# A change to a kernel

A Trainium2 kernel in raw Bass. Each change is traced through the code before it is run; then its result is given, and at the end why.

## The inputs

The reference program's inputs, by name, type and shape:

~~~text
x: float32 [8, 64, 256]
ctx_1024: float32 [8, 1601, 256]
L0_xattn_Wq: float32 [256, 256]
L0_xattn_bq: float32 [256]
L0_xattn_Wk: float32 [256, 256]
L0_xattn_bk: float32 [256]
L0_xattn_Wv: float32 [256, 256]
L0_xattn_bv: float32 [256]
L0_xattn_Wo: float32 [256, 256]
L0_xattn_bo: float32 [256]
L0_attn_Wq: float32 [256, 256]
L0_attn_bq: float32 [256]
L0_attn_Wl: float32 [256, 64]
L0_attn_bl: float32 [64]
L0_attn_Wk: float32 [64, 256]
L0_attn_bk: float32 [256]
L0_attn_Wv: float32 [64, 256]
L0_attn_bv: float32 [256]
L0_attn_Wo: float32 [256, 256]
L0_attn_bo: float32 [256]
L0_ffn_gate_w: bfloat16 [32, 256]
L0_ffn_bias: float32 [32]
L0_ffn_W1: bfloat16 [32, 256, 128]
L0_ffn_W3: bfloat16 [32, 256, 128]
L0_ffn_W2: bfloat16 [32, 128, 256]
L0_ffn_sw1: bfloat16 [128, 256]
L0_ffn_sw3: bfloat16 [128, 256]
L0_ffn_sw2: bfloat16 [256, 128]
L1_xattn_Wq: float32 [256, 256]
L1_xattn_Wkv: float32 [256, 32]
L1_xattn_Wo: float32 [256, 256]
L1_attn_Wqkv: float32 [768, 256]
L1_attn_bqkv: float32 [768]
L1_attn_Wout: float32 [256, 256]
L1_attn_bout: float32 [256]
L1_attn_gamma: float32 [256]
L1_attn_beta: float32 [256]
L1_ffn_Wg: float32 [256, 8]
L1_ffn_bg: float32 [8]
L1_ffn_W1: float32 [8, 256, 1024]
L1_ffn_b1: float32 [8, 1024]
L1_ffn_W2: float32 [8, 1024, 256]
L1_ffn_b2: float32 [8, 256]
~~~

## The kernel

This version passes the check below. Parts that the changes do not touch are left out, as marked.

~~~python
import concourse.bass as bass
from concourse import mybir
from contextlib import ExitStack
F32 = mybir.dt.float32
BF16 = mybir.dt.bfloat16
F16 = mybir.dt.float16
U32 = mybir.dt.uint32
I32 = mybir.dt.int32
ALU = mybir.AluOpType
ACT = mybir.ActivationFunctionType
AX = mybir.AxisListType
P = 128
NB, T, D = 8, 64, 256
TOK = NB * T
TT = TOK // P
C = D // P
H, HD = 16, 16
SCALE = HD ** -0.5
NEG = -3.0e38
EPS = 1e-5
S = 1601
KT_N = -(-S // P)
SP = KT_N * P
K_LAST = S - (KT_N - 1) * P
NPART = 6
KQ = NPART * HD
KQ2 = KQ + 2
NH, HS = 2 * NB, 7
REM0 = 3 * 512
REM = S - REM0
REM_AT = REM + REM % 2
CH = 13
E0, E0T, I0, K0, CAP = 32, 33, 128, 4, 256
E1, DH = 8, 1024
XS = 64.0
MORE = TOK // P - 1
NBLK = E1 + MORE
HC = DH // P
WSLOTS = 4
W_COLS = {"0x": 0, "0a": 4 * D, "1x": 6 * D + 64, "1a": 8 * D + 96, "g": 12 * D + 96}
W_TOTAL = 12 * D + 96 + E1
BC = {n: 2 * i for i, n in enumerate(["0x_q", "0x_k", "0x_v", "0a_q", "0a_k", "0a_v", "1a_q", "1a_k", "1a_v"])}
BC_L = 18
BR = {n: D * i for i, n in enumerate(["0x_o", "0a_o", "1a_o", "gamma", "beta"])}
BR_E, BR_G, BR_TOTAL = 5 * D, 5 * D + E0, 5 * D + E0 + E1
CF = {"ident": 0, "vmask": 128, "iota": 132, "blk": 260, "power": 276}
CF_TOTAL = 280
CB = {"ident": 0, "mask": 128, "upper": 640, "ones": 768}
CB_TOTAL = 896
def build(nc, a, out, scratch_x, scratch_y, scratch_g):
    with ExitStack() as ctx:
        def sb(name, shape, dt=F32):
            return ctx.enter_context(nc.sbuf_tensor(name, shape, dt))
        def sem(name):
            return ctx.enter_context(nc.semaphore(name))
        cf = sb("const_f32", [P, CF_TOTAL])
        cb = sb("const_bf16", [P, CB_TOTAL], BF16)
        wall = sb("attn_weights", [P, C, W_TOTAL])
        wkv_sb = sb("context_kv_weights", [P, C, 32])
        wkv_l = sb("latent_kv_weights", [64, 2 * D])
        bcol = sb("bias_columns", [P, 20])
        brow = sb("bias_rows", [P, BR_TOTAL])
# ... lines 63 to 79 left out
        HALF = C * DH
# ... lines 81 to 89 left out
        def r2(n, dt=F32):
            at = used[0]
            used[0] += n
            assert used[0] <= 15344
            ap = R2[:, at:at + n]
            return ap if dt == F32 else ap.bitcast(dt)
# ... lines 96 to 109 left out
        rs = [r2(16).rearrange("p (j x) -> p j x", j=8) for _ in range(2)]
        bkm = r2(C * 4).rearrange("p (m v) -> p m v", m=C)
        assert used[0] <= 13000
        un = r2(TT * D).rearrange("p (t n) -> p t n", t=TT)
        used[0] = 0
        qf = r2(TT * D).rearrange("p (a n) -> p a n", n=HD)
        q_r1 = r2(TT * D).rearrange("p (a n) -> p a n", n=HD)
        Qs = r2(TT * H * KQ // 2, BF16).rearrange("p (a n) -> p a n", n=KQ)
        QT = r2(TT * H * P // 2, BF16).rearrange("p (b h q) -> p b h q", b=NB, h=H)
        NP_ = 4
        probs = [r2(1024) for _ in range(NP_)]
        mp = [r2(16).rearrange("p (q c) -> p q c", c=4) for _ in range(2)]
        nm = [r2(4) for _ in range(2)]
        NM = [r2(4, BF16).rearrange("p (q c) -> p q c", c=2) for _ in range(2)]
        oT = [r2(128) for _ in range(2)]
        rc = [r2(4) for _ in range(2)]
        yn = [r2(P).rearrange("p (r c d) -> p r c d", r=2, c=4) for _ in range(2)]
        used[0] = 0
        xp = [r2(C * TOK // 2, F16).rearrange("p (c t) -> p c t", c=C) for _ in range(2)]
        w0 = [r2(768 // 2, BF16) for _ in range(4)]
        sa = [r2(TOK) for _ in range(2)]
        tb = r2(TOK)
        t2 = [r2(TOK) for _ in range(2)]
        hr = [r2(TOK) for _ in range(2)]
        hp = [[r2(TOK // 2, BF16) for _ in range(3)] for _ in range(4)]
        gT = r2(TOK)
        gb = [r2(TOK) for _ in range(4)]
        g_sc = r2(TT * E0).rearrange("p (t e) -> p t e", e=E0)
        g_sb = r2(TT * E0).rearrange("p (t e) -> p t e", e=E0)
        g_v8 = r2(TT * 8).rearrange("p (t e) -> p t e", e=8)
        g_i8 = r2(TT * 8, U32).rearrange("p (t e) -> p t e", e=8)
# ... lines 141 to 168 left out
        ps = ctx.enter_context(nc.psum_tensor("ps", [P, 8, 512], F32))
        def bank(i, n=512):
            return ps[:, i, 0:n]
        ident = cf[:, 0:128]
        vmask = cf[:, CF["vmask"]:CF["vmask"] + 4]
        iota = cf[:, CF["iota"]:CF["iota"] + 128]
# ... lines 175 to 178 left out
        def w(key, at, n):
            o = W_COLS[key] + at
            return lambda c, lo=0, k=n: wall[:, c, o + lo:o + lo + k]
        def chunks_by(u):
            return min(CH * NH, CH + 3 * (u + 1), 20 + -(-CH * (u + 1) // HS))
        QUERY_TURNS = {(0, s_): (1 + s_ // 2, s_ % 2) for s_ in range(2 * TT - 2)}
        def key_tiles(s):
            return [k for k in (2 * s, 2 * s + 1) if k < KT_N]
        def sems(prefix, names):
            return {n: sem(f"{prefix}_{n}") for n in names.split()}
        const_in = sem("const_in")
# ... lines 190 to 202 left out
        ATT = "ln xt_ps xt bk q_ps k_ps v_ps lat_ps lat qe ke ve v0 xb sc z ex pt_ps pt pv y yt_ps yt o_ps x"
        PER_STAGE = {"ln": TT, "xt_ps": 2, "xt": 2, "bk": 1, "q_ps": 2, "k_ps": 2, "v_ps": NB, "lat_ps": 0, "lat": 0,
                     "qe": 2, "ke": 8, "ve": 4, "v0": 1, "xb": 1, "sc": TT, "z": TT, "ex": TT, "pt_ps": TT, "pt": 2 * TT,
                     "pv": TT, "y": TT, "yt_ps": 2, "yt": 2, "o_ps": TT, "x": TT}
        att = sems("attn", ATT)
        st = {n: {**att, "stage": i} for i, n in enumerate(("0x", "0a", "1a"))}
        BANKS = {"0x": dict(xt=3, lat=7, q=5, k=3, v=(7, 5), sc=(3,), pt=5, vo=(7,), yt=3, out=(5, 6, 7, 3)),
                 "1a": dict(xt=0, q=2, k=4, v=(6, 7), sc=(0, 2), pt=4, vo=(6, 7), yt=0, out=(2, 3, 4, 5))}
        BANKS["0a"] = BANKS["0x"]
        for n in st:
            st[n]["banks"] = BANKS[n]
        CONTEXT = {("0x", 2): [("project", 0)], ("0x", 3): [("turn", 0), ("project", 1)], ("0x", 4): [("keys", 0)],
                   ("0x", 5): [("turn", 1), ("project", 2)], ("0x", 6): [("keys", 1)], ("0x", 7): [("turn", 2), ("project", 3)],
                   ("0x", 8): [("keys", 2)], ("0x", 9): [("turn", 3)], ("0x", 10): [("keys", 3), ("project", 4)],
                   ("0x", 11): [("turn", 4), ("project", 5)], ("0a", 1): [("keys", 4), ("turn", 5)], ("0a", 2): [("project", 6)],
                   ("0a", 3): [("keys", 5)], ("0a", 4): [("turn", 6)], ("0a", 5): [("project", 7)], ("0a", 6): [("keys", 6)],
                   ("0a", 7): [("turn", 7)], ("0a", 9): [("keys", 7)]}
        def base(s, name):
            return s["stage"] * PER_STAGE[name] if "stage" in s else 0
        mq = sems("mq", "neg ln xt_ps xt q_ps qhi qf qs qdup qt_ps qt qt_b a_ps a_max nm row_ps row s_ps exp pv o o_ps y y_ps yt out_ps x")
        m0 = sems("m0", "ln xt_ps xt x_hi x_lo log_ps sig mask pos_ps gate gt_ps gt up_a up_b silu t g r hi mid lo down x gates_out")
        gb_in = [sem(f"gb_in{i}") for i in range(4)]
        w0_in = [sem(f"w0_in{i}") for i in range(4)]
        m1 = sems("m1", "zero zeroed ln xt_ps xt log_ps mask pos_ps slot sent h_ps act y_ps y back out xg_ps xgt")
        w1_in = [sem(f"w1_in{i}") for i in range(WSLOTS)]
        w2_in = [sem(f"w2_in{i}") for i in range(WSLOTS)]
        bias_in = sem("bias_in")
        more_bias_in = sem("more_bias_in")
        stored = sem("stored")
        XG = [(0, 1), (1, 5), (5, NBLK)]
        xg_in = [sem(f"xg_in{i}") for i in range(len(XG))]
        out_done = sem("out_done")
        def link(eng, chain, ins):
            chain[1] += 1
            ins.then_inc(chain[0], 1)
            eng.wait_ge(chain[0], chain[1])
        def bc(ap, shape):
            return ap.to_broadcast(shape)
        CFG = {"0x": (True, "0x_q", "0x_k", "0x_v", "0x_o", srcT),
# ... lines 242 to 245 left out
        def _(sp):
            sp.dma_start(x[:], a["x"].rearrange("(t p) n -> p t n", p=P)).then_inc(x_in, 16)
            sp.dma_start(cf[:], a["cf"]).then_inc(const_in, 16)
            sp.dma_start(cb[:], a["cb"]).then_inc(const_in, 16)
            sp.dma_start(wkv_sb[:], a["wkv"].rearrange("(c p) n -> p c n", p=P)).then_inc(wkv_in, 16)
# ... lines 251 to 258 left out
            sp.dma_start(scratch_x.rearrange("(j p) n -> p j n", p=P),
                         bc(zero_f[:].unsqueeze(1), [P, NBLK, D])).then_inc(m1["zeroed"], 16)
            sp.wait_ge(kv["proj"], NB)
            sp.wait_ge(m0["ln"], TT)
            for n in range(4):
                sp.dma_start(w0[n], a["moe0"][n]).then_inc(w0_in[n], 16)
# ... lines 265 to 274 left out
            def expert(j):
                return j if j < E1 else sp.value_load(f_bi[0:1, j - E1:j - E1 + 1], min_val=0, max_val=E1 - 1)
            def load_w1(j):
                sp.dma_start(w1_s[j % WSLOTS], w1_v[bass.ds(expert(j), 1)].rearrange("e p c n -> p (e c) n")).then_inc(w1_in[j % WSLOTS], 16)
            def load_w2(j):
                sp.dma_start(w2_s[j % WSLOTS], w2_v[bass.ds(expert(j), 1)].rearrange("e p k n -> p (e k) n")).then_inc(w2_in[j % WSLOTS], 16)
            def store(lo_, hi_):
                sp.wait_ge(m1["y"], hi_)
                sp.dma_start(scratch_y[lo_ * P:hi_ * P, :].rearrange("(j p) n -> p j n", p=P), y_f[:, lo_:hi_, :]).then_inc(stored, 16)
# ... lines 284 to 288 left out
            load_w1(2)
            sp.wait_ge(mq["pv"], NH * HS)
            sp.dma_start(b1_s[:, 0:E1, :], a["b1"]).then_inc(bias_in, 16)
            sp.dma_start(b2_s[:, 0:E1, :].rearrange("p j n -> p (j n)"), a["b2row"].partition_broadcast(P)).then_inc(bias_in, 16)
# ... lines 293 to 300 left out
            for j in range(WSLOTS, NBLK):
                sp.wait_ge(m1["h_ps"], 2 * (j - WSLOTS + 1))
                load_w1(j)
                sp.wait_ge(m1["y_ps"], j - WSLOTS + 1)
                load_w2(j)
                if j == 7:
# ... lines 307 to 314 left out
        def _(pool):
            def lk(ins):
                link(pool, pool_chain, ins)
# ... lines 318 to 343 left out
            def root(lo_=0, hi_=TT):
                roots[0] += 1
                pool.wait_ge(var_ready, roots[0])
                lk(pool.tensor_scalar(rstd[:, lo_:hi_], mv[:, lo_:hi_, 1:2], EPS, None, ALU.add))
                pool.tensor_tensor(rstd[:, lo_:hi_], rstd[:, lo_:hi_], cf[:, CF["power"]:CF["power"] + hi_ - lo_].unsqueeze(2), ALU.pow).then_inc(rstd_ready, 1)
            def add_bias(n):
                s = st[n]
                src_x = xn if n == "1a" else x
                o = BR[n + "_o"]
                pool.wait_ge(s["ln"], base(s, "ln") + TT)
                pool.tensor_tensor(xb[:], src_x[:], bc(brow[:, o:o + D].unsqueeze(1), [P, TT, D]),
                                   ALU.add).then_inc(s["xb"], 1)
# ... lines 356 to 366 left out
            root()
            pool.wait_ge(m0["ln"], TT)
            for n in range(E0T):
                pool.wait_ge(m0["hi"], n + 1)
# ... lines 371 to 374 left out
            root(1, TT)
            for t in range(TT):
                a_ = slice(t * H, (t + 1) * H)
                Qg = Qs[:, a_, :].rearrange("p a (g d) -> p a g d", d=HD)
                pool.wait_ge(mq["qf" if t else "qhi"], t + 1)
                if t:
                    lk(pool.tensor_tensor(q_r1[:, a_, :], qf[:, a_, :], Qg[:, :, 0], ALU.subtract))
                    pool.tensor_copy(Qg[:, :, 1], Qg[:, :, 0])
                    lk(pool.tensor_copy(Qg[:, :, 2], q_r1[:, a_, :]))
                    pool.tensor_tensor(Qg[:, :, 4], q_r1[:, a_, :], Qg[:, :, 2], ALU.subtract)
                    pool.tensor_copy(Qg[:, :, 3], Qg[:, :, 0])
                else:
                    pool.tensor_copy(Qg[:, :, 3], Qg[:, :, 0])
                    pool.wait_ge(mq["qs"], 1)
                pool.tensor_copy(Qg[:, :, 5], Qg[:, :, 2]).then_inc(mq["qdup"], 1)
            for g in range(1, NH):
                pool.wait_ge(mq["neg"], g)
                if g >= 2:
                    pool.wait_ge(mq["row_ps"], g - 1)
                lk(pool.tensor_copy(NM[g % 2][:, :, 0], nm[g % 2]))
                pool.tensor_tensor(NM[g % 2][:, :, 1], nm[g % 2], NM[g % 2][:, :, 0], ALU.subtract).then_inc(mq["nm"], 1)
            pool.wait_ge(mq["x"], TT)
            lk(pool.memset(v_sm, 0.0))
            pool.memset(v_sm[0:64, :, :, 32:33], 1.0).then_inc(st["1a"]["v0"], 1)
            pool.memset(v_sm[64:128, :, :, 33:34], 1.0).then_inc(st["1a"]["v0"], 1)
            pool.wait_ge(st["1a"]["v0"], 4)
            root()
            add_bias("1a")
            root()
            root()
            pool.wait_ge(m1["ln"], TT)
            pool.wait_ge(m1["zeroed"], 16)
            pool.wait_ge(m1["slot"], 2)
            for t in range(TT):
                pool.indirect_dma_start(
                    out=scratch_x[:, :], out_offset=bass.IndirectOffsetOnAxis(ap=f_si[:, t:t + 1], axis=0),
                    in_=xn[:, t, :], in_offset=None).then_inc(m1["sent"], 16)
# ... lines 412 to 418 left out
        def _(act):
# ... lines 420 to 426 left out
            def kv_projected(b):
                act.wait_ge(kv["proj"], b + 1)
                if b >= 2:
                    act.wait_ge(kv["turned"], b - 1)
                act.activation(kvT_sb[b % 2][0:96, :], ps[0:96, 0, :], ACT.Copy)
                act.activation(kvT_sb[b % 2][96:128, 0:P], ps[96:128, 0, 0:P], ACT.Copy).then_inc(kv["turn_sb"], 2)
            def kv_turned(b):
                act.wait_ge(kv["turned"], b + 1)
                if b >= 2:
                    act.wait_ge(kv["dup"], b - 1)
                src = ps[:, 0, :].rearrange("p (u g n) -> p g u n", u=4, g=4)
                act.activation(kvs[b % 2][:, 0:12, :].rearrange("p (g u) n -> p g u n", g=3), src[:, 0:3], ACT.Copy)
                act.activation(kvs[b % 2][:, 12, :], src[:, 3, 0], ACT.Copy).then_inc(kv["raw"], 1)
            def keys_turned(b):
                act.wait_ge(kv["keys_ps"], b + 1)
                act.activation(kT[0:KQ2, b, :], ps[0:KQ2, 1:3, :].rearrange("p b n -> p (b n)").bitcast(BF16)[:, 0:SP], ACT.Copy).then_inc(kv["keys"], 1)
            def context(n, i):
                for what, b in CONTEXT.get((n, i), ()):
                    if what == "project":
                        kv_projected(b)
                    elif what == "turn":
                        kv_turned(b)
                    else:
                        keys_turned(b)
            def turned_x(s, at):
                act.wait_ge(s["xt_ps"], base(s, "xt_ps") + 1)
                act.activation(xnT[:, 0, :], bank(at), ACT.Copy).then_inc(s["xt"], 1)
            def attn_steps(n):
                masked, qb, kb, vb, ob, src = CFG[n]
# ... lines 456 to 464 left out
                for m in range(C):
                    act.wait_ge(s["q_ps"], base(s, "q_ps") + m + 1)
                    act.activation(q_T[:, m, :], bank(at["q"] + m), ACT.Identity,
                                   bias=bcol[:, BC[qb] + m:BC[qb] + m + 1]).then_inc(s["qe"], 1)
# ... lines 469 to 473 left out
                for v in range(4):
                    act.activation(k_Tm[:, 1, v, :], bank(at["k"] + 1), ACT.Identity, bias=bkm[:, 1, v:v + 1],
                                   scale=vmask[:, v:v + 1]).then_inc(s["ke"], 1)
                yield
                act.wait_ge(s["v_ps"], base(s, "v_ps") + 4)
                if n != "0a":
                    act.wait_ge(s["v0"], 2 if s["stage"] == 0 else 4)
                for xh in range(2):
                    act.activation(v_sm[64 * xh:64 * xh + 64, 0:4, :, 16 * xh:16 * xh + 16],
                                   ps[64 * xh:64 * xh + 64, at["v"][0], :].rearrange("p (b j d) -> p b j d", b=4, j=8),
                                   ACT.Copy).then_inc(s["ve"], 1)
                yield
                for i in range(TT + 2):
# ... lines 487 to 489 left out
                    if 1 <= i <= TT:
                        t = i - 1
                        act.wait_ge(s["pt_ps"], base(s, "pt_ps") + t + 1)
                        if t >= 2:
                            act.wait_ge(s["pv"], base(s, "pv") + t - 1)
                        act.activation(pT[t % 2][:, 0:4, :], bank(at["pt"]).rearrange("p (j q) -> p j q", j=4), ACT.Copy).then_inc(s["pt"], 1)
                    yield
                for c in range(C):
                    act.wait_ge(s["yt_ps"], base(s, "yt_ps") + c + 1)
                    act.activation(yT[:, c, :], bank(at["yt"] + c), ACT.Identity,
                                   bias=bcol[:, BC[vb] + c:BC[vb] + c + 1]).then_inc(s["yt"], 1)
                yield
                yield
            def attn(n):
                for i, _ in enumerate(attn_steps(n)):
                    context(n, i)
            attn("0x")
            attn("0a")
            turned_x(m0, 5)
            act.wait_ge(m0["xt"], 2)
            act.activation(xp[0], xnT[:], ACT.Copy, scale=XS).then_inc(m0["x_hi"], 1)
            act.wait_ge(m0["log_ps"], 1)
            act.activation(g_sc, bank(4, TT * E0).rearrange("p (t e) -> p t e", e=E0), ACT.Exp, scale=-1.0 / XS).then_inc(m0["sig"], 1)
            def mid(n):
                act.wait_ge(m0["r"], n + 1)
                act.activation(hp[n % 4][1], hr[n % 2], ACT.Copy).then_inc(m0["mid"], 1)
            for n in range(E0T):
                act.wait_ge(m0["up_a"], n + 1)
# ... lines 518 to 520 left out
                if n == 0:
                    act.wait_ge(m0["gt_ps"], 1)
                    act.activation(gT[0:E0, :], ps[0:E0, 5, :], ACT.Copy).then_inc(m0["gt"], 1)
                if n >= 1:
                    mid(n - 1)
                act.wait_ge(m0["g"], n + 1)
                if n >= 4:
                    act.wait_ge(m0["down"], n - 3)
                act.activation(hp[n % 4][0], t2[n % 2], ACT.Copy).then_inc(m0["hi"], 1)
            mid(E0T - 1)
            act.wait_ge(mq["xt_ps"], 1)
            act.activation(xnT[:, :, 0:P], ps[:, 6, 0:256].rearrange("p (c q) -> p c q", c=C), ACT.Copy).then_inc(mq["xt"], 1)
            def scaled_queries(t):
                act.wait_ge(mq["q_ps"], t + 1)
                q_ps = bank((7, 6, 7, 0)[t], D).rearrange("p (h d) -> p h d", h=H)
                if t == 0:
                    act.mul(Qs[:, 0:H, 0:HD], q_ps, SCALE).then_inc(mq["qhi"], 1)
                    act.wait_ge(mq["qhi"], 1)
                    act.activation(Qs[:, 0:H, HD:2 * HD], Qs[:, 0:H, 0:HD], ACT.Copy).then_inc(mq["qf"], 1)
                    return
                act.mul(qf[:, t * H:(t + 1) * H, :], q_ps, SCALE)
                act.mul(Qs[:, t * H:(t + 1) * H, 0:HD], q_ps, SCALE).then_inc(mq["qf"], 1)
            def queries_turned(t, h8, at):
                act.wait_ge(mq["qt_ps"], 2 * t + h8 + 1)
                act.activation(QT[0:KQ, 2 * t:2 * t + 2, 8 * h8:8 * h8 + 8, :].rearrange("p b h q -> p h b q"),
                               ps[0:KQ, at, :].bitcast(BF16).rearrange("p (h b q) -> p h b q", h=8, b=2), ACT.Copy).then_inc(mq["qt"], 1)
            scaled_queries(0)
            for c in range(C):
                act.wait_ge(mq["xt_ps"], 2 + c)
                act.activation(xnT[:, c, P:TOK], bank(c, TOK - P), ACT.Copy).then_inc(mq["xt"], 1)
            act.wait_ge(mq["qt_ps"], 1)
            act.activation(QT[0:KQ, 0:2, 0:4, :].rearrange("p b h q -> p h b q"),
                           ps[0:KQ, 2, 0:256].bitcast(BF16).rearrange("p (h b q) -> p h b q", h=4, b=2), ACT.Copy).then_inc(mq["qt"], 1)
            queries_turned(0, 1, 3)
            for t in range(1, TT):
                scaled_queries(t)
            act.activation(exp_warm[:], xnT[:, 0, 0:1], ACT.Exp)
            def row(g):
                act.wait_ge(mq["row_ps"], g + 1)
                act.activation(QT[KQ:KQ2, g // 2, 8 * (g % 2):8 * (g % 2) + 8, :],
                               ps[KQ:KQ2, 6, :].rearrange("p (h q) -> p h q", h=8), ACT.Copy).then_inc(mq["row"], 1)
            def sums_out(g):
                act.wait_ge(mq["pv"], HS * (g + 1))
                if g >= 2:
                    act.wait_ge(mq["o_ps"], g - 1)
                act.activation(oT[g % 2], bank(7, P), ACT.Copy).then_inc(mq["o"], 1)
            def y_out(b):
                act.wait_ge(mq["y_ps"], b + 1)
                act.activation(yT[:, :, b * T:(b + 1) * T], ps[:, 6, 256:384].rearrange("p (x q) -> p x q", x=2), ACT.Copy).then_inc(mq["yt"], 1)
            row(0)
            for g in range(NH):
                for s_ in range(HS):
                    u = g * HS + s_
                    n_keys = len(key_tiles(s_))
                    act.wait_ge(mq["s_ps"], u + 1)
                    if u >= NP_:
                        act.wait_ge(mq["pv"], u - NP_ + 1)
                    pr = 2 * (u % 2)
                    act.activation(probs[u % NP_][:, 0:512 * n_keys],
                                   ps[:, pr:pr + n_keys, :].rearrange("p b n -> p (b n)"), ACT.Exp).then_inc(mq["exp"], 1)
                    if s_ == 0 and g >= 1:
                        sums_out(g - 1)
                    if (g, s_ - 1) in QUERY_TURNS:
                        queries_turned(*QUERY_TURNS[g, s_ - 1], 6)
                    if s_ == 4 and g >= 2 and g % 2 == 0:
                        y_out(g // 2 - 1)
                    if s_ == 5 and g + 1 < NH:
                        row(g + 1)
            sums_out(NH - 1)
            y_out(NB - 1)
            attn("1a")
            turned_x(m1, 0)
            act.wait_ge(m1["zero"], 1)
            act.activation(gelu_warm[:], zero_f[:, 0:1], ACT.Gelu)
            act.wait_ge(m1["sent"], 16 * TT)
            for i, (lo_, hi_) in enumerate(XG):
                act.dma_start(xg[:, lo_:hi_, :], scratch_x[lo_ * P:hi_ * P, :].rearrange("(j p) n -> p j n", p=P)).then_inc(xg_in[i], 16)
            act.wait_ge(bias_in, 32)
            for j in range(NBLK):
                if j == E1:
                    act.wait_ge(more_bias_in, 32 * MORE)
                if j >= 2:
                    act.wait_ge(m1["y_ps"], j - 1)
                for hh in range(2):
                    act.wait_ge(m1["h_ps"], 2 * j + hh + 1)
# ... lines 606 to 610 left out
        def _(dve):
            def lk(ins):
                link(dve, dve_chain, ins)
            variances = [0]
            def measure(src, lo_=0, hi_=TT):
                for t in range(lo_, hi_):
                    ins = dve.bn_stats(stats[:, t, :], src[:, t, :])
                lk(ins)
                for t in range(lo_, hi_):
                    ins = dve.bn_aggr(mv[:, t, :], stats[:, t, :])
                variances[0] += 1
                ins.then_inc(var_ready, 1)
                return variances[0]
            def scale(src, dst, done, n, lo_=0, hi_=TT):
                dve.wait_ge(rstd_ready, n)
                for t in range(lo_, hi_):
                    ins = dve.tensor_scalar(dst[:, t, :], src[:, t, :], mv[:, t, 0:1], rstd[:, t, :], ALU.subtract, ALU.mult)
                    if done is not None:
                        ins.then_inc(done, 1)
                if done is None:
                    lk(ins)
            def normalise(src, dst, done):
                scale(src, dst, done, measure(src))
            def turned_x(s, at):
                dve.wait_ge(s["xt_ps"], base(s, "xt_ps") + 2)
                dve.tensor_copy(xnT[:, 1, :], bank(at + 1)).then_inc(s["xt"], 1)
            def attn(n):
                masked, qb, kb, vb, ob, src = CFG[n]
# ... lines 639 to 651 left out
                for v in range(4):
                    dve.tensor_scalar(k_Tm[:, 0, v, :], bank(at["k"]), bcol[:, BC[kb]:BC[kb] + 1], vmask[:, v:v + 1],
                                      ALU.add, ALU.mult).then_inc(s["ke"], 1)
                dve.wait_ge(s["v_ps"], base(s, "v_ps") + 8)
                if n != "0a":
# ... lines 657 to 660 left out
                for i in range(TT + 2):
                    if i < TT:
# ... lines 663 to 668 left out
                        dve.tensor_tensor(z[i % 2].rearrange("p (h k) -> p h k", k=T), sc,
                                          bc(mx[i % 2].unsqueeze(2), [P, 16, T]), ALU.subtract).then_inc(s["z"], 1)
                    if 1 <= i <= TT:
                        t = i - 1
                        dve.wait_ge(s["pt_ps"], base(s, "pt_ps") + t + 1)
                        if t >= 2:
                            dve.wait_ge(s["pv"], base(s, "pv") + t - 1)
                        dve.tensor_copy(pT[t % 2][:, 4:8, :], bank(at["pt"] + 1).rearrange("p (j q) -> p j q", j=4)).then_inc(s["pt"], 1)
                    if i >= 2:
                        t = i - 2
                        o = bank(at["vo"][t % len(at["vo"])], 272).rearrange("p (j n) -> p j n", n=34)
                        dve.wait_ge(s["pv"], base(s, "pv") + t + 1)
                        lk(dve.reciprocal(rs[t % 2], o[:, :, 32:34]))
                        dve.tensor_tensor(y_sm[:, t, :].rearrange("p (j x d) -> p j x d", j=8, x=2),
# ... lines 683 to 699 left out
            def after_stage(s):
                dve.wait_ge(s["x"], base(s, "x") + TT)
# ... lines 702 to 707 left out
            dve.wait_ge(m0["x_hi"], 1)
            dve.scalar_tensor_tensor(out=xp[1], in0=xnT[:], scalar=XS, in1=xp[0], op0=ALU.mult, op1=ALU.subtract).then_inc(m0["x_lo"], 1)
            dve.wait_ge(m0["sig"], 1)
            lk(dve.tensor_scalar(g_sc, g_sc, 1.0, None, ALU.add))
# ... lines 712 to 732 left out
            dve.scalar_tensor_tensor(out=g_w, in0=ps[:, 4, 128:256].rearrange("p (t e) -> p t e", e=E0),
                                     scalar=float(CAP), in1=g_w, op0=ALU.is_lt, op1=ALU.mult).then_inc(m0["gate"], 1)
            def lo(n):
                dve.wait_ge(m0["mid"], n + 1)
                dve.tensor_tensor(hp[n % 4][2], hr[n % 2], hp[n % 4][1], ALU.subtract).then_inc(m0["lo"], 1)
            for n in range(E0T):
# ... lines 739 to 749 left out
                else:
                    if n >= 2:
                        dve.wait_ge(m0["r"], n - 1)
                    dve.wait_ge(gb_in[n % 4], 16 * (n // 4 + (n % 4 != 0)))
                    dve.tensor_tensor(t2[n % 2], gb[n % 4], tb, ALU.mult).then_inc(m0["g"], 1)
                if n >= 1:
                    lo(n - 1)
# ... lines 757 to 768 left out
            q_ps = bank(7, D).rearrange("p (h d) -> p h d", h=H)
            dve.wait_ge(mq["qhi"], 1)
            dve.scalar_tensor_tensor(Qg[:, :, 2], q_ps, SCALE, Qg[:, :, 0], ALU.mult, ALU.subtract).then_inc(mq["qs"], 1)
            lk(dve.scalar_tensor_tensor(q_r1[:, 0:H, :], q_ps, SCALE, Qg[:, :, 0], ALU.mult, ALU.subtract))
            dve.wait_ge(mq["qs"], 1)
            dve.tensor_tensor(Qg[:, :, 4], q_r1[:, 0:H, :], Qg[:, :, 2], ALU.subtract).then_inc(mq["qs"], 1)
            dve.wait_ge(mq["qt_ps"], 1)
            dve.tensor_copy(QT[0:KQ, 0:2, 4:8, :].rearrange("p b h q -> p h b q"),
                            ps[0:KQ, 6, 0:256].bitcast(BF16).rearrange("p (h b q) -> p h b q", h=4, b=2)).then_inc(mq["qt_b"], 1)
            def maxima(lo_, hi_):
                for n in range(lo_, hi_):
                    g, j = n // CH, n % CH
                    dve.wait_ge(mq["a_ps"], n + 1)
                    if j < CH - 1:
                        ins = dve.tensor_reduce(mp[g % 2][:, j // 3, j % 3:j % 3 + 1], bank(4 + n % 2), AX.X, ALU.max)
                    else:
                        ins = dve.tensor_reduce(mp[g % 2][:, :, 3], bank(4 + n % 2, 4 * REM_AT).rearrange("p (q k) -> p q k", q=4)[:, :, 0:REM],
                                                AX.X, ALU.max)
                    ins.then_inc(mq["a_max"], 1)
                    if j == CH - 1:
                        dve.wait_ge(mq["a_max"], CH * (g + 1))
                        if g >= 2:
                            dve.wait_ge(mq["nm"], g - 1)
                        neg = dve.tensor_reduce(nm[g % 2], mp[g % 2], AX.X, ALU.max, negate=True)
                        if g == 0:
                            lk(neg)
                            lk(dve.tensor_copy(NM[0][:, :, 0], nm[0]))
                            dve.tensor_tensor(NM[0][:, :, 1], nm[0], NM[0][:, :, 0], ALU.subtract).then_inc(mq["nm"], 1)
                        else:
                            neg.then_inc(mq["neg"], 1)
            def outputs(g):
                dve.wait_ge(mq["o_ps"], g + 1)
                o = ps[:, 6, 0:P].rearrange("p (c n) -> p c n", c=4)
                lk(dve.reciprocal(rc[g % 2], o[:, :, 16]))
                b, r = g // 2, g % 2
                if b >= 2:
                    dve.wait_ge(mq["y_ps"], b - 1)
                dve.tensor_tensor(yn[b % 2][:, r], o[:, :, 0:16], bc(rc[g % 2].unsqueeze(2), [P, 4, HD]), ALU.mult).then_inc(mq["y"], 1)
            def add_out(t):
                dve.wait_ge(mq["out_ps"], t + 1)
                dve.tensor_tensor(x[:, t, :], bank(4 + t % 2, D), x[:, t, :], ALU.add).then_inc(mq["x"], 1)
            maxima(0, chunks_by(-1))
            for u in range(NH * HS):
                maxima(chunks_by(u - 1), chunks_by(u))
                if u >= HS and u % HS == 2:
                    outputs(u // HS - 1)
            for t in range(TT - 1):
                add_out(t)
            outputs(NH - 1)
            add_out(TT - 1)
            after_stage(mq)
            attn("1a")
            after_stage(st["1a"])
            normalise(x, xn, m1["ln"])
            turned_x(m1, 0)
            dve.wait_ge(m1["log_ps"], 1)
            lk(dve.tensor_tensor(f_lg, bank(2, TT * 8).rearrange("p (t e) -> p t e", e=8),
                                 bc(brow[:, BR_G:BR_G + 8].unsqueeze(1), [P, TT, 8]), ALU.add))
            for t in range(TT):
                ins = dve.max(f_v8[:, t, :], f_lg[:, t, :])
            lk(ins)
            for t in range(TT):
                ins = dve.max_index(f_i8[:, t, :], f_v8[:, t, :], f_lg[:, t, :])
            lk(ins)
# ... lines 833 to 843 left out
            lk(dve.tensor_tensor(f_cmp, bc(f_c.unsqueeze(1), [P, 16, 8]), bc(cf[:, CF["blk"]:CF["blk"] + 16].unsqueeze(2), [P, 16, 8]), ALU.is_le))
# ... lines 845 to 856 left out
            def block_turned(j):
                dve.wait_ge(m1["xg_ps"], j + 1)
                if j >= 2:
                    dve.wait_ge(m1["h_ps"], 2 * (j - 1))
                dve.tensor_copy(xgT[j % 2], bank(0, D).rearrange("p (c n) -> p c n", c=C)).then_inc(m1["xgt"], 1)
# ... lines 862 to 864 left out
            for j in range(NBLK):
                if j + 2 < NBLK:
                    block_turned(j + 2)
                if j == E1:
                    dve.wait_ge(more_bias_in, 32 * MORE)
                dve.wait_ge(m1["y_ps"], j + 1)
                dve.tensor_tensor(y_f[:, j, :], bank(3 + j % 2, D), b2_s[:, j, :], ALU.add).then_inc(m1["y"], 1)
            dve.wait_ge(m1["back"], 16 * TT)
            dve.tensor_tensor(x[:], x[:], y_back, ALU.add).then_inc(m1["out"], 1)
        @block.tensor
        def _(pe):
            pe.wait_ge(const_in, 32)
            def keep_clock(n, at):
                for _ in range(n):
                    pe.matmul(bank(at), ident_b, mask_b, start=True, stop=True, skip_group_check=True)
# ... lines 880 to 892 left out
            def kv_turn(b):
                pe.wait_ge(kv["turn_sb"], 2 * (b + 1))
                for u in range(4):
                    r = P if u == 0 else 96
                    ins = pe.transpose(ps[:, 0, u * P:u * P + r], kvT_sb[b % 2][0:r, u * P:(u + 1) * P], ident[0:r, 0:r])
                ins.then_inc(kv["turned"], 1)
            def keys_turn(b):
                pe.wait_ge(kv["dup"], b + 1)
                if b >= 1:
                    pe.wait_ge(kv["keys"], b)
                for t in range(KT_N):
                    at = ps[0:KQ2, 1 + t // 8, :].bitcast(BF16)[:, (t % 8) * P:(t % 8 + 1) * P]
                    ins = pe.transpose(at, Ks[b % 2][:, t, 0:KQ2], ident_b)
                ins.then_inc(kv["keys_ps"], 1)
            def context(n, i):
                for what, b in CONTEXT.get((n, i), ()):
                    if what == "project":
                        kv_project(b)
                    elif what == "turn":
                        kv_turn(b)
                    else:
                        keys_turn(b)
            def turn_x(s, at, n_keep, keep_at):
                keep_clock(n_keep, keep_at)
                pe.wait_ge(s["ln"], base(s, "ln") + TT)
                for c in range(C):
                    for t in range(TT):
                        ins = pe.transpose(ps[:, at + c, t * P:(t + 1) * P], xn[:, t, c * P:(c + 1) * P], ident)
                    ins.then_inc(s["xt_ps"], 1)
            def mm2(dst, lhs, rhs):
                for c in range(C):
                    ins = pe.matmul(dst, lhs(c), rhs(c), start=(c == 0), stop=(c == C - 1))
                return ins
# ... lines 926 to 988 left out
                def turn_probs(t):
                    pe.wait_ge(s["ex"], base(s, "ex") + t + 1)
                    if t == 0:
                        pe.wait_ge(s["ve"], base(s, "ve") + 4)
                    else:
                        pe.wait_ge(s["pt"], base(s, "pt") + 2 * t)
                    zv = z[t % 2].rearrange("p (r m v k) -> p r m (v k)", r=2, m=2, v=4)
                    for j in range(8):
                        m, r, vp = j // 4, (j // 2) % 2, j % 2
                        ins = pe.transpose(ps[:, at["pt"] + j // 4, (j % 4) * P:(j % 4 + 1) * P],
                                           zv[:, r, m, vp * P:(vp + 1) * P], ident)
                    ins.then_inc(s["pt_ps"], 1)
                def values(t):
                    depth = len(at["vo"])
                    pe.wait_ge(s["pt"], base(s, "pt") + 2 * t + 2)
                    if t >= depth:
                        pe.wait_ge(s["y"], base(s, "y") + t - depth + 1)
                    for j in range(8):
                        for b2 in range(2):
                            ins = pe.matmul(ps[64 * b2:64 * b2 + 64, at["vo"][t % depth], j * 34:(j + 1) * 34],
                                            pT[t % 2][:, j, 64 * b2:64 * b2 + 64], v_sm[:, 2 * t + b2, j, :],
                                            start=True, stop=True, skip_group_check=True)
                    ins.then_inc(s["pv"], 1)
# ... lines 1012 to 1032 left out
            def attn(n):
                for i, _ in enumerate(attn_steps(n)):
                    context(n, i)
# ... lines 1036 to 1048 left out
            def up(n):
                wn = w0[n % 4]
                pe.wait_ge(w0_in[n % 4], 16 * (n // 4 + 1))
                if n >= 2:
                    pe.wait_ge(m0["t"], n - 1)
                for half, dst in ((0, n % 2), (1, 2 + n % 2)):
                    for c in range(C):
                        for k in range(2):
                            ins = pe.matmul(bank(dst), wn[:, c * 256 + half * 128:c * 256 + half * 128 + 128], xp[k][:, c, :],
                                            start=(c == 0 and k == 0), stop=(c == 1 and k == 1))
                    ins.then_inc(m0["up_a" if half == 0 else "up_b"], 1)
# ... lines 1060 to 1071 left out
            def down(n):
                pe.wait_ge(m0["lo"], n + 1)
                for t in range(TT):
                    for k in range(3):
                        ins = pe.matmul(ps[:, 6 + t // 2, (t % 2) * D:(t % 2) * D + D], hp[n % 4][k][:, t * P:(t + 1) * P],
                                        w0[n % 4][:, 512:768], start=(n == 0 and k == 0 and t % 2 == 0),
                                        stop=(n == E0T - 1 and k == 2), skip_group_check=True)
                ins.then_inc(m0["down"], 1)
# ... lines 1080 to 1089 left out
            keep_clock(14, 5)
            pe.wait_ge(mq["ln"], 1)
            pe.wait_ge(m0["x"], TT)
            for c in range(C):
                ins = pe.transpose(ps[:, 6, c * P:(c + 1) * P], xn[:, 0, c * P:(c + 1) * P], ident)
            ins.then_inc(mq["xt_ps"], 1)
            def queries(t):
                pe.wait_ge(mq["xt"], 3 if t else 1)
                if t == 1:
                    pe.wait_ge(mq["qt_b"], 1)
                mm2(bank((7, 6, 7, 0)[t], D), lambda c: xnT[:, c, t * P:(t + 1) * P], lambda c: wq(c)).then_inc(mq["q_ps"], 1)
            def turn_queries(t, h8, at):
                if t == 0:
                    pe.wait_ge(mq["qs"], 2)
                    pe.wait_ge(mq["qf"], 1)
                else:
                    pe.wait_ge(mq["qt"], 2 * t + h8)
                pe.wait_ge(mq["qdup"], t + 1)
                for i in range(8):
                    to, j = (6, i - 4) if (t, h8) == (0, 0) and i >= 4 else (at, i)
                    ins = pe.transpose(ps[0:KQ, to, :].bitcast(BF16)[:, j * P:(j + 1) * P], Qs[:, t * H + 8 * h8 + i, :], ident_b)
                ins.then_inc(mq["qt_ps"], 1)
            def maxima(lo_, hi_):
                for n in range(lo_, hi_):
                    g, j = n // CH, n % CH
                    b, r = g // 2, g % 2
                    if j == 0:
                        pe.wait_ge(mq["qt"], 2 * (b // 2) + r + 1)
                    if n == 6:
                        pe.wait_ge(mq["qt_b"], 1)
                    if n >= 2:
                        pe.wait_ge(mq["a_max"], n - 1)
                    at = 4 + n % 2
                    if j < CH - 1:
                        h, c = 8 * r + 2 * (j // 3), j % 3
                        for i in range(4):
                            ins = pe.matmul(ps[32 * i:32 * i + 32, at, :], QT[0:KQ, b, h + i // 2, 32 * (i % 2):32 * (i % 2) + 32],
                                            kT[0:KQ, b, 512 * c:512 * c + 512], start=True, stop=True, skip_group_check=True)
                    else:
                        for q in range(4):
                            for i in range(4):
                                h = 8 * r + 2 * q + i // 2
                                ins = pe.matmul(ps[32 * i:32 * i + 32, at, q * REM_AT:q * REM_AT + REM],
                                                QT[0:KQ, b, h, 32 * (i % 2):32 * (i % 2) + 32],
                                                kT[0:KQ, b, REM0:S], start=True, stop=True, skip_group_check=True)
                    ins.then_inc(mq["a_ps"], 1)
            def rows(g):
                pe.wait_ge(mq["nm"], g + 1)
                if g >= 1:
                    pe.wait_ge(mq["row"], g)
                if g >= 2:
                    pe.wait_ge(mq["y"], g - 1)
                if g >= 3:
                    pe.wait_ge(mq["yt"], (g - 1) // 2)
                for q in range(4):
                    ins = pe.matmul(ps[KQ:KQ2, 6, q * P:(q + 1) * P], NM[g % 2][:, q, :], ident_b, start=True, stop=True, skip_group_check=True)
                ins.then_inc(mq["row_ps"], 1)
            def scores(u):
                g, s_ = u // HS, u % HS
                b, r = g // 2, g % 2
                if s_ == 0:
                    pe.wait_ge(mq["row"], g + 1)
                if u >= 2:
                    pe.wait_ge(mq["exp"], u - 1)
                for i, k in enumerate(key_tiles(s_)):
                    for c in range(4):
                        ins = pe.matmul(ps[32 * c:32 * c + 32, 2 * (u % 2) + i, :], kT[0:KQ2, b, k * P + 32 * c:k * P + 32 * c + 32],
                                        QT[0:KQ2, b, 8 * r:8 * r + 8, :].rearrange("p h q -> p (h q)"), start=True, stop=True,
                                        skip_group_check=True)
                ins.then_inc(mq["s_ps"], 1)
            def values(u):
                g, s_ = u // HS, u % HS
                b = g // 2
                pe.wait_ge(mq["exp"], u + 1)
                if s_ == 0 and g >= 1:
                    pe.wait_ge(mq["o"], g)
                for i, k in enumerate(key_tiles(s_)):
                    rows_ = P if k < KT_N - 1 else K_LAST
                    for c in range(4):
                        ins = pe.matmul(ps[32 * c:32 * c + 32, 7, 0:P], v_ctx[0:rows_, b, k, :],
                                        probs[u % NP_][0:rows_, 512 * i + P * c:512 * i + P * (c + 1)], start=(k == 0), stop=(k == KT_N - 1),
                                        skip_group_check=True)
                ins.then_inc(mq["pv"], 1)
            def turn_out(g):
                pe.wait_ge(mq["o"], g + 1)
                pe.wait_ge(mq["row"], min(g + 2, NH))
                pe.wait_ge(mq["qt"], min(2 * TT, 2 + sum(at <= (g + 1, 1) for at in QUERY_TURNS)))
                pe.transpose(ps[:, 6, 0:P], oT[g % 2], ident).then_inc(mq["o_ps"], 1)
            def turn_y(b):
                pe.wait_ge(mq["y"], 2 * b + 2)
                pe.transpose(ps[:, 6, 256:384], yn[b % 2].rearrange("p r c d -> p (r c d)"), ident).then_inc(mq["y_ps"], 1)
            def project_out(t):
                pe.wait_ge(mq["yt"], 2 * t + 2)
                if t >= 2:
                    pe.wait_ge(mq["x"], t - 1)
                mm2(bank(4 + t % 2, D), lambda c: yT[:, c, t * P:(t + 1) * P], lambda c: wo(c)).then_inc(mq["out_ps"], 1)
            queries(0)
            pe.wait_ge(mq["ln"], TT)
            for c in range(C):
                for t in range(1, TT):
                    ins = pe.transpose(ps[:, c, (t - 1) * P:t * P], xn[:, t, c * P:(c + 1) * P], ident)
                ins.then_inc(mq["xt_ps"], 1)
            turn_queries(0, 0, 2)
            turn_queries(0, 1, 3)
# ... lines 1194 to 1197 left out
            maxima(2 * TT, chunks_by(-1))
            pe.wait_ge(mq["qf"], TT)
            keep_clock(7, 7)
            rows(0)
# ... lines 1202 to 1228 left out
            turn_x(m1, 0, 60, 6)
            pe.wait_ge(m1["xt"], 2)
            for t in range(TT):
                ins = mm2(ps[:, 2, t * 8:(t + 1) * 8], lambda c: xnT[:, c, t * P:(t + 1) * P], lambda c: wg(c))
# ... lines 1233 to 1243 left out
            def turn_block(j):
                for i, (lo_, _) in enumerate(XG):
                    if j == lo_:
                        pe.wait_ge(xg_in[i], 16)
                if j >= 1:
                    pe.wait_ge(m1["xgt"], j)
                for c in range(C):
                    ins = pe.transpose(ps[:, 0, c * P:(c + 1) * P], xg[:, j, c * P:(c + 1) * P], ident)
                ins.then_inc(m1["xg_ps"], 1)
            def up(j):
                pe.wait_ge(m1["xgt"], j + 1)
                pe.wait_ge(w1_in[j % WSLOTS], 16 * (j // WSLOTS + 1))
                for hh in range(2):
                    if j >= 2:
                        pe.wait_ge(m1["act"], 2 * (j - 2) + hh + 1)
                    for k in range(4 * hh, 4 * hh + 4):
                        ins = mm2(ps[:, (1, 6)[j % 2] + hh, (k % 4) * P:(k % 4 + 1) * P],
                                  lambda c: w1_s[j % WSLOTS][:, c, k * P:(k + 1) * P], lambda c: xgT[j % 2][:, c, :])
                    ins.then_inc(m1["h_ps"], 1)
            def down(j):
                pe.wait_ge(w2_in[j % WSLOTS], 16 * (j // WSLOTS + 1))
                if j >= 2:
                    pe.wait_ge(m1["y"], j - 1)
                for k in range(HC):
                    if k % 4 == 0:
                        pe.wait_ge(m1["act"], 2 * j + k // 4 + 1)
                    ins = pe.matmul(bank(3 + j % 2, D), hT[j % 2][:, k, :], w2_s[j % WSLOTS][:, k, :],
                                    start=(k == 0), stop=(k == HC - 1))
                ins.then_inc(m1["y_ps"], 1)
            turn_block(0)
            up(0)
# ... lines 1275 to 1281 left out
def kernel(**inputs):
# ... lines 1283 to 1287 left out
    def cols(b):
        return b.reshape(C, P).T
# ... lines 1290 to 1310 left out
    ar["gate"] = cc(g["L0_ffn_gate_w"].T)
    bf = ar["gate"].dtype
    w1 = _np.concatenate([g["L0_ffn_sw1"].T[None], g["L0_ffn_W1"]])
    w3 = _np.concatenate([g["L0_ffn_sw3"].T[None], g["L0_ffn_W3"]])
    w2 = _np.concatenate([g["L0_ffn_sw2"].T[None], g["L0_ffn_W2"]])
    ar["moe0"] = cc(_np.concatenate([w1[:, :P], w3[:, :P], w1[:, P:], w3[:, P:], w2], axis=2))
    ar["w1"], ar["w2"], ar["b2"] = (cc(g["L1_ffn_" + k]) for k in ("W1", "W2", "b2"))
    ar["b2row"] = ar["b2"].reshape(1, E1 * D)
    ar["b1"] = cc(g["L1_ffn_b1"].reshape(E1, HC, P).transpose(2, 0, 1))
    cf = _np.zeros((P, CF_TOTAL), _np.float32)
    cf[:, 0:128] = _np.eye(P)
    for v in range(4):
        cf[:, CF["vmask"] + v] = (_np.arange(P) // HD) % 4 == v
    cf[:, CF["iota"]:CF["iota"] + 128] = _np.arange(128)
    cf[:, CF["blk"]:CF["blk"] + 16] = _np.arange(16)
    cf[:, CF["power"]:] = -0.5
    ar["cf"] = cf
    cb = _np.zeros((P, CB_TOTAL), _np.float32)
    cb[:, 0:128] = _np.eye(P)
    q, k = _np.arange(P) % T, _np.arange(T)
    cb[:, CB["mask"]:CB["mask"] + 512] = _np.tile(_np.where(k[None] > q[:, None], NEG, 0.0), (1, 8))
    cb[:, CB["upper"]:CB["upper"] + 128] = _np.arange(P)[:, None] < _np.arange(P)[None]
    cb[:, CB["ones"]:CB["ones"] + 128] = 1
    ar["cb"] = cb.astype(bf)
    nc = _bacc.Bacc("TRN2", target_bir_lowering=False, num_devices=1)
    aps = {k: nc.dram_tensor("in_" + k, v.shape, mybir.dt.from_np(v.dtype), kind="ExternalInput").ap() for k, v in ar.items()}
    out = nc.dram_tensor("out_0", (TOK, D), F32, kind="ExternalOutput").ap()
    sx = nc.dram_tensor("slots_x", (NBLK * P, D), F32, kind="Internal").ap()
    sy = nc.dram_tensor("slots_y", (NBLK * P, D), F32, kind="Internal").ap()
    sg = nc.dram_tensor("gates", (E0, TOK), F32, kind="Internal").ap()
    build(nc, aps, out, sx, sy, sg)
# ... lines 1342 to 1344 left out
~~~

## The check

Each version is built for the chip and then run in the instruction-level simulator with its race detector on. The run must end, and the outputs must be finite and agree with the reference within bounds. A version can fail by a data race, a semaphore race, a deadlock, NaN or inf, wrong values, a read of memory that it has not written, or a refusal by the build. The simulator fills memory that was never written with NaN and refuses most reads of bytes that still belong to an earlier tile. The race detector takes semaphore waits and drains, with what follows from them, as order. Queue order serves between TensorE's matmuls and transposes, except in the row-tile case below; on another engine it does not order a compute instruction's write after an earlier compute instruction's read, whatever the distance. It also counts as data races, when nothing orders them, two engines on one PSUM bank and 32-partition quadrant, reads included; two matmuls from different row tiles of one tiling mode into one bank and quadrant; and two Pool instructions in which different Q7 cores both read or both write the same 16 partitions, the cores being counted from each operand's start partition. A wait on an engine's compute instruction covers its earlier compute instructions. Most reads of SBUF or PSUM bytes last written under another tensor's name are refused, padding included.

## Change 1, to the kernel above

~~~diff
--- before.py
+++ after.py
@@ -43,8 +43,8 @@
 BC_L = 18
 BR = {n: D * i for i, n in enumerate(["0x_o", "0a_o", "1a_o", "gamma", "beta"])}
 BR_E, BR_G, BR_TOTAL = 5 * D, 5 * D + E0, 5 * D + E0 + E1
-CF = {"ident": 0, "vmask": 128, "iota": 132, "blk": 260, "power": 276}
-CF_TOTAL = 280
+CF = {"ident": 0, "vmask": 128, "iota": 132, "blk": 260, "power": 276, "inverse": 280}
+CF_TOTAL = 284
 CB = {"ident": 0, "mask": 128, "upper": 640, "ones": 768}
 CB_TOTAL = 896
 def build(nc, a, out, scratch_x, scratch_y, scratch_g):
@@ -122,6 +122,7 @@
         nm = [r2(4) for _ in range(2)]
         NM = [r2(4, BF16).rearrange("p (q c) -> p q c", c=2) for _ in range(2)]
         oT = [r2(128) for _ in range(2)]
+        o_sb = [r2(128) for _ in range(2)]
         rc = [r2(4) for _ in range(2)]
         yn = [r2(P).rearrange("p (r c d) -> p r c d", r=2, c=4) for _ in range(2)]
         used[0] = 0
@@ -219,7 +220,7 @@
                    ("0a", 7): [("turn", 7)], ("0a", 9): [("keys", 7)]}
         def base(s, name):
             return s["stage"] * PER_STAGE[name] if "stage" in s else 0
-        mq = sems("mq", "neg ln xt_ps xt q_ps qhi qf qs qdup qt_ps qt qt_b a_ps a_max nm row_ps row s_ps exp pv o o_ps y y_ps yt out_ps x")
+        mq = sems("mq", "neg ln xt_ps xt q_ps qhi qf qs qdup qt_ps qt qt_b a_ps a_max nm row_ps row s_ps exp pv o o_ps o_sb y y_ps yt out_ps x")
         m0 = sems("m0", "ln xt_ps xt x_hi x_lo log_ps sig mask pos_ps gate gt_ps gt up_a up_b silu t g r hi mid lo down x gates_out")
         gb_in = [sem(f"gb_in{i}") for i in range(4)]
         w0_in = [sem(f"w0_in{i}") for i in range(4)]
@@ -387,12 +388,24 @@
                     pool.tensor_copy(Qg[:, :, 3], Qg[:, :, 0])
                     pool.wait_ge(mq["qs"], 1)
                 pool.tensor_copy(Qg[:, :, 5], Qg[:, :, 2]).then_inc(mq["qdup"], 1)
+            def outputs(g):
+                pool.wait_ge(mq["o_sb"], g + 1)
+                o = o_sb[g % 2].rearrange("p (c n) -> p c n", c=4)
+                b, r = g // 2, g % 2
+                if b >= 2:
+                    pool.wait_ge(mq["y_ps"], b - 1)
+                lk(pool.tensor_tensor(rc[g % 2], o[:, :, 16], cf[:, CF["inverse"]:CF["inverse"] + 4], ALU.pow))
+                pool.tensor_tensor(yn[b % 2][:, r], o[:, :, 0:16], bc(rc[g % 2].unsqueeze(2), [P, 4, HD]), ALU.mult).then_inc(mq["y"], 1)
             for g in range(1, NH):
+                if g >= 2:
+                    outputs(g - 2)
                 pool.wait_ge(mq["neg"], g)
                 if g >= 2:
                     pool.wait_ge(mq["row_ps"], g - 1)
                 lk(pool.tensor_copy(NM[g % 2][:, :, 0], nm[g % 2]))
                 pool.tensor_tensor(NM[g % 2][:, :, 1], nm[g % 2], NM[g % 2][:, :, 0], ALU.subtract).then_inc(mq["nm"], 1)
+            outputs(NH - 2)
+            outputs(NH - 1)
             pool.wait_ge(mq["x"], TT)
             lk(pool.memset(v_sm, 0.0))
             pool.memset(v_sm[0:64, :, :, 32:33], 1.0).then_inc(st["1a"]["v0"], 1)
@@ -564,6 +577,11 @@
                 if g >= 2:
                     act.wait_ge(mq["o_ps"], g - 1)
                 act.activation(oT[g % 2], bank(7, P), ACT.Copy).then_inc(mq["o"], 1)
+            def turned_out(g):
+                act.wait_ge(mq["o_ps"], g + 1)
+                if g >= 2:
+                    act.wait_ge(mq["y"], g - 1)
+                act.activation(o_sb[g % 2], ps[:, 6, 0:P], ACT.Copy).then_inc(mq["o_sb"], 1)
             def y_out(b):
                 act.wait_ge(mq["y_ps"], b + 1)
                 act.activation(yT[:, :, b * T:(b + 1) * T], ps[:, 6, 256:384].rearrange("p (x q) -> p x q", x=2), ACT.Copy).then_inc(mq["yt"], 1)
@@ -582,11 +600,14 @@
                         sums_out(g - 1)
                     if (g, s_ - 1) in QUERY_TURNS:
                         queries_turned(*QUERY_TURNS[g, s_ - 1], 6)
+                    if s_ == 2 and g >= 1:
+                        turned_out(g - 1)
                     if s_ == 4 and g >= 2 and g % 2 == 0:
                         y_out(g // 2 - 1)
                     if s_ == 5 and g + 1 < NH:
                         row(g + 1)
             sums_out(NH - 1)
+            turned_out(NH - 1)
             y_out(NB - 1)
             attn("1a")
             turned_x(m1, 0)
@@ -796,25 +817,14 @@
                             dve.tensor_tensor(NM[0][:, :, 1], nm[0], NM[0][:, :, 0], ALU.subtract).then_inc(mq["nm"], 1)
                         else:
                             neg.then_inc(mq["neg"], 1)
-            def outputs(g):
-                dve.wait_ge(mq["o_ps"], g + 1)
-                o = ps[:, 6, 0:P].rearrange("p (c n) -> p c n", c=4)
-                lk(dve.reciprocal(rc[g % 2], o[:, :, 16]))
-                b, r = g // 2, g % 2
-                if b >= 2:
-                    dve.wait_ge(mq["y_ps"], b - 1)
-                dve.tensor_tensor(yn[b % 2][:, r], o[:, :, 0:16], bc(rc[g % 2].unsqueeze(2), [P, 4, HD]), ALU.mult).then_inc(mq["y"], 1)
             def add_out(t):
                 dve.wait_ge(mq["out_ps"], t + 1)
                 dve.tensor_tensor(x[:, t, :], bank(4 + t % 2, D), x[:, t, :], ALU.add).then_inc(mq["x"], 1)
             maxima(0, chunks_by(-1))
             for u in range(NH * HS):
                 maxima(chunks_by(u - 1), chunks_by(u))
-                if u >= HS and u % HS == 2:
-                    outputs(u // HS - 1)
             for t in range(TT - 1):
                 add_out(t)
-            outputs(NH - 1)
             add_out(TT - 1)
             after_stage(mq)
             attn("1a")
@@ -1138,7 +1148,7 @@
                 if g >= 1:
                     pe.wait_ge(mq["row"], g)
                 if g >= 2:
-                    pe.wait_ge(mq["y"], g - 1)
+                    pe.wait_ge(mq["o_sb"], g - 1)
                 if g >= 3:
                     pe.wait_ge(mq["yt"], (g - 1) // 2)
                 for q in range(4):
@@ -1172,6 +1182,8 @@
                 ins.then_inc(mq["pv"], 1)
             def turn_out(g):
                 pe.wait_ge(mq["o"], g + 1)
+                if g >= 1:
+                    pe.wait_ge(mq["o_sb"], g)
                 pe.wait_ge(mq["row"], min(g + 2, NH))
                 pe.wait_ge(mq["qt"], min(2 * TT, 2 + sum(at <= (g + 1, 1) for at in QUERY_TURNS)))
                 pe.transpose(ps[:, 6, 0:P], oT[g % 2], ident).then_inc(mq["o_ps"], 1)
@@ -1323,7 +1335,8 @@
         cf[:, CF["vmask"] + v] = (_np.arange(P) // HD) % 4 == v
     cf[:, CF["iota"]:CF["iota"] + 128] = _np.arange(128)
     cf[:, CF["blk"]:CF["blk"] + 16] = _np.arange(16)
-    cf[:, CF["power"]:] = -0.5
+    cf[:, CF["power"]:CF["inverse"]] = -0.5
+    cf[:, CF["inverse"]:] = -1.0
     ar["cf"] = cf
     cb = _np.zeros((P, CB_TOTAL), _np.float32)
     cb[:, 0:128] = _np.eye(P)
~~~

### Trace

1. The hunks, in order.
 - `CF` gains "inverse" at 280 and `CF_TOTAL` becomes 284.
 - R2 gains `o_sb`, two buffers of 128 floats, ahead of `rc` and `yn`.
 - A semaphore `mq["o_sb"]` is added.
 - Pool gains `outputs(g)`, called as `outputs(g - 2)` at the head of loop trips g >= 2, then for 14 and 15.
 - ACT gains `turned_out(g)`, copying bank 6 columns 0:128 to `o_sb[g % 2]`, at `s_ == 2` and at the end.
 - DVE loses `outputs` and its calls.
 - PE `rows` waits on `o_sb` g - 1 in place of `y`, and `turn_out` also waits on `o_sb` g.
 - The host fills `power` columns with -0.5 and `inverse` columns with -1.0.

2. Constants. `cf` is [P, 284] on both sides, and the DMA moves all of it. `root` reads at most columns 276:280, still -0.5. `outputs` reads 280:284, all -1.0. Each is written under `const_f32` at the start. Pool's earlier `root` uses the same table, and `o_sb` on Pool arrives through ACT and PE, where PE began with `pe.wait_ge(const_in, 32)`. That closes the unwritten-read question.

3. Space in R2, in floats: qf 1024, q_r1 1024, Qs 3072, QT 4096, probs 4096 give 13312. Adding mp 32, nm 8, NM 8, oT 256 gives 13616. Then o_sb 256, rc 8 and yn 256 reach 14136, against the limit 15344, so 1208 floats (4832 bytes) remain. `cf` grows by 16 bytes per partition; the whole SBUF total cannot be formed because allocations are left out.

4. Operand rules. The Trainium skill's page on PSUM says that GpSimd cannot touch PSUM. Pool reads `o_sb`, `cf` and `rc`, all SBUF; only ACT reads `ps[:, 6, 0:P]`. Shapes: `o[:, :, 16]` is [P,4], the exponent [P,4], `rc` [P,4]; the product is [P,4,16] against a broadcast [P,4,16]. The pow form on Pool is the one `root` already uses. Column 16 holds the softmax sum, the same column that `reciprocal` took, and it is a sum of exponentials, so power -1 gives the same quotient to rounding.

5. Can Pool's own two instructions race? `rc` is written by the pow inside `lk`, which waits on the chain before the multiply. The rewrite of `rc[g % 2]` in `outputs(g)` follows the read in `outputs(g - 2)`. Between them stands the `lk` of `outputs(g - 1)`, and that wait covers the earlier multiply. For g = 15, the `lk` of `outputs(14)` covers `outputs(13)`. All operands start at partition 0, so each core stays on its own 16 partitions.

6. Buffer reuse of `o_sb`. `turned_out(g)` waits `y` >= g - 1, which means outputs 0..g - 2 are done. g = 2 needs y 1, hence `outputs(0)`; g = 15 needs 14, hence `outputs(13)`. Pool reads after `o_sb` >= g + 1. Both directions are ordered.

7. Buffer `yn`. For b = 2, Pool waits y_ps >= 1, so `turn_y(0)` has read slot 0. PE reads after `y` >= 2b + 2, both halves written. The removed DVE wait has been carried over unchanged.

8. Bank 6: could PE write it while ACT copies it? The writers are `rows`, `turn_queries`, `turn_y` and `turn_out`.
 - `rows(g)` waits `o_sb` g - 1, so turned_out(0..g - 2) are finished: rows(2) needs 1, rows(15) needs 14.
 - `turn_y(b)` waits `y` 2b + 2, which follows `o_sb` 2b + 2.
 - `turn_out(g)` waits `o_sb` g, plus `row` g + 2 and the query count; at g = 15 these are 15, 16 and 8.
 - `turn_queries` belongs to slots 0 and 1 of groups 1 to 3. `turn_out(g)` waits for every turn up to (g + 1, 1), so it follows them, and the next group's turns follow `rows`, as scores with `s_ == 0` need `row`.
 The PE main loop (1202-1228) is left out, so the exact positions are not visible. The other readers of bank 6 in the loop are ACT's, and DVE no longer reads it there, which removes a pair that could collide.

9. Deadlock, first trips. Pool trip 1 has no outputs, so `nm` reaches 2 as before and `rows(1)` proceeds. Trip 2 begins with `outputs(0)`, needing `o_sb` 1, which ACT posts in group 1 at `s_ == 2` after `o_ps` 1. `turn_out(0)` needs o 1 (ACT group 1, `s_ == 0`), row 2 (ACT group 0, `s_ == 5`) and qt 4, from ACT's slots before the copy. Nothing there needs Pool's trip 2. `rows(2)` needs nm 3, hence `outputs(0)`; the old line already made it need `y` 1, the same event.

10. A middle trip, g = 8. Does ACT now block too early at `turned_out(7)`, after exp of u = 58? PE `scores(u)` needs exp u - 1, so scores(60) needs only the exps through 58, issued before the copy; scores(61) would need exp 59. `turn_out(7)` must therefore be queued before scores(61) and values(59). The loop is left out, yet the old DVE call at `u % HS == 2` held back maxima there, and the wait for query turns through slot 1 places the transpose around slot 1 or 2. ACT's `y_out` at slot 4 comes after it. No cycle shows in the printed lines; this placement is the largest residue.

11. DVE side. At u = 7g + 2, `chunks_by` gives 20 + 13g + 6 = 13g + 26, so maxima of group g + 1 are just complete. Its wait is `nm` >= g, met by Pool trip g - 1, containing `outputs(g - 3)`, long past. Pool's delay of `nm` through `outputs` therefore does not turn back on DVE.

12. Last trips. ACT runs sums_out(15), turned_out(15), y_out(7). turned_out(15) needs o_ps 16 and y 14. Pool then does outputs(14) and outputs(15), PE turn_y(7) gets y 16, ACT posts yt 8, and project_out(3) feeds `add_out(3)`. DVE's add_out(0..2) need only yt 2, 4 and 6, from earlier groups. Pool waits `x` TT only after both outputs.

13. Reuse after the stage. The new yn end, 14136, may meet other R2 layouts. 1a starts past `x` TT, which follows turn_y, Pool's reads and ACT's copies. Before the stage, ACT's first `o_sb` write follows PE's `mq["ln"]` TT wait. Lines 141 to 168 are left out.

14. Weighing. No race, illegal operand or cycle was found. The riskiest new access is ACT's bank 6 read against PE's next write there, closed by `pe.wait_ge(mq["o_sb"], g - 1)` in `rows`, the new wait in `turn_out`, and `y` in `turn_y`. What remains is the unseen PE slot of `turn_out` and total SBUF space. The forecast is a pass.

Verdict before the run: it passes the check (chance of passing: 83 in 100).

### Result

The version passed the check. It also gave the right result on a Trainium2 chip.

## Why change 1 passed

A near version was refused by the build:

~~~text
ValueError: I-638 (InstTensorTensor): ins[0], tensor 'ps', is in PSUM, which the Pool engine (nc.gpsimd) cannot read or write, and the compiler refuses it. Issue this instruction on nc.vector or nc.scalar, or give it a tensor in SBUF
  line 1343, in kernel: build(nc, aps, out, sx, sy, sg)
  line 314, in build: @block.gpsimd
  line 400, in _: outputs(g - 2)
  line 396, in outputs: lk(pool.tensor_tensor(rc[g % 2], o[:, :, 16], cf[:, CF["inverse"]:CF["inverse"] + 4], ALU.pow))
~~~

From that version to this one (the hunks that bear on the fault; one other is left out):

~~~diff
--- before.py
+++ after.py
@@ -123,4 +123,5 @@
         NM = [r2(4, BF16).rearrange("p (q c) -> p q c", c=2) for _ in range(2)]
         oT = [r2(128) for _ in range(2)]
+        o_sb = [r2(128) for _ in range(2)]
         rc = [r2(4) for _ in range(2)]
         yn = [r2(P).rearrange("p (r c d) -> p r c d", r=2, c=4) for _ in range(2)]
@@ -389,6 +390,6 @@
                 pool.tensor_copy(Qg[:, :, 5], Qg[:, :, 2]).then_inc(mq["qdup"], 1)
             def outputs(g):
-                pool.wait_ge(mq["o_ps"], g + 1)
-                o = ps[:, 6, 0:P].rearrange("p (c n) -> p c n", c=4)
+                pool.wait_ge(mq["o_sb"], g + 1)
+                o = o_sb[g % 2].rearrange("p (c n) -> p c n", c=4)
                 b, r = g // 2, g % 2
                 if b >= 2:
@@ -577,4 +578,9 @@
                     act.wait_ge(mq["o_ps"], g - 1)
                 act.activation(oT[g % 2], bank(7, P), ACT.Copy).then_inc(mq["o"], 1)
+            def turned_out(g):
+                act.wait_ge(mq["o_ps"], g + 1)
+                if g >= 2:
+                    act.wait_ge(mq["y"], g - 1)
+                act.activation(o_sb[g % 2], ps[:, 6, 0:P], ACT.Copy).then_inc(mq["o_sb"], 1)
             def y_out(b):
                 act.wait_ge(mq["y_ps"], b + 1)
@@ -595,4 +601,6 @@
                     if (g, s_ - 1) in QUERY_TURNS:
                         queries_turned(*QUERY_TURNS[g, s_ - 1], 6)
+                    if s_ == 2 and g >= 1:
+                        turned_out(g - 1)
                     if s_ == 4 and g >= 2 and g % 2 == 0:
                         y_out(g // 2 - 1)
@@ -600,4 +608,5 @@
                         row(g + 1)
             sums_out(NH - 1)
+            turned_out(NH - 1)
             y_out(NB - 1)
             attn("1a")
@@ -1140,5 +1149,5 @@
                     pe.wait_ge(mq["row"], g)
                 if g >= 2:
-                    pe.wait_ge(mq["y"], g - 1)
+                    pe.wait_ge(mq["o_sb"], g - 1)
                 if g >= 3:
                     pe.wait_ge(mq["yt"], (g - 1) // 2)
@@ -1174,4 +1183,6 @@
             def turn_out(g):
                 pe.wait_ge(mq["o"], g + 1)
+                if g >= 1:
+                    pe.wait_ge(mq["o_sb"], g)
                 pe.wait_ge(mq["row"], min(g + 2, NH))
                 pe.wait_ge(mq["qt"], min(2 * TT, 2 + sum(at <= (g + 1, 1) for at in QUERY_TURNS)))
~~~

The easiest break was the engine limit. `outputs` moves to Pool, and its source, the transposed sums, lies in PSUM bank 6. The PSUM page of the Trainium skill says GpSimd cannot touch PSUM. The near version let Pool wait on `mq["o_ps"]` and read `ps[:, 6, 0:P]`. The build refused it, naming `ins[0], tensor 'ps'` in the `ALU.pow` line. The message and the skill page agree.

Here ACT copies the bank with `act.activation(o_sb[g % 2], ps[:, 6, 0:P], ACT.Copy)`, and Pool waits on `mq["o_sb"]` and reads `o_sb[g % 2]`, which is SBUF.

The extra hop needs its own ordering. `act.wait_ge(mq["y"], g - 1)` keeps ACT from overwriting a buffer before `outputs(g - 2)` has read it. In `rows`, `pe.wait_ge(mq["o_sb"], g - 1)` keeps PE off bank 6 until the copy of group g - 2 is done; `turn_out` waits for `o_sb` g, so all earlier copies are done. `turn_y` waits for `y` 2b + 2, which follows the copies through group 2b + 1. The near run shows only the operand refusal; dropping one of these waits is not run.

The trace in hindsight. The forecast was right. Step 4 decided it, with ACT alone reading the bank; steps 6 and 8 gave the buffer and bank waits.

Step 8, "slots 0 and 1 of groups 1 to 3", is false: those pairs are the values (t, h8) of `QUERY_TURNS`; its keys put all six turns in group 0, slots 0 to 5. Its inference that later turns follow `rows` falls with it. Its writer list also omits `queries(1)`, which writes bank 6.

Step 9, "qt 4", is false: for g = 0 all six keys are at most (1, 1), so `turn_out(0)` needs 8.

Step 11's 13g + 26 holds for g = 1 to 14 only: `chunks_by` gives 22 at g = 0 and is capped at 208 at g = 15; its conclusion does not rest on those two.

Steps 3, 8, 10 and 13 met left-out lines; step 10 guessed where `turn_out` is queued, and the query-turn wait that it leans on is 8 for every g, so that wait does not place the transpose in slot 1 or 2. The pass settles the doubts about deadlock and total space for this build.

To carry over. When work that reads a matmul or transpose result moves to Pool, check that each operand is in SBUF. If a copy on another engine supplies it, check that the waits guarding the PSUM bank follow that copy and that the copy's buffer is guarded against reuse.
